# A change to a kernel

A Trainium2 kernel in Tile. Each change is traced through the code before it is run; then its result is given, and at the end why.

## The inputs

From the reference program:

~~~python
kernel_name = 'mk_adj_preln_d2_adj_512_32636e'
def setup_inputs(seed: int = 0):
    np.random.seed(seed)
    _w = jnp.asarray
    def _rec_inputs():
        import jax
        import jax.numpy as jnp
        _gk = jax.random.key(seed)
        x = 7.22e-05 + 1 * jax.random.normal(jax.random.fold_in(_gk, 1), (64, 256, 512), jnp.float32)
        _w = (1.0 + jnp.arange(256, dtype=jnp.float32)) ** -0.5
        _w = _w / _w.mean()
        _pij = jnp.clip(0.015625 * _w[:, None] * _w[None, :], 0.0, 1.0)
        _a = jax.random.uniform(jax.random.fold_in(_gk, 2), (256, 256)) < _pij
        _a = jnp.logical_or(_a, jnp.eye(256, dtype=bool))
        adj = _a.astype(jnp.int32)
        return x, adj
    x, adj = _rec_inputs()
    def _L0_gnn_setup():
        import jax, jax.numpy as jnp
        import numpy as np
        B, N, D = (8, 2048, 512)
        NEG_SLOPE = 0.2
        key = jax.random.key(seed)
        k1, k2, k3, k4, k5 = jax.random.split(key, 5)
        x = jax.random.normal(k1, (B, N, D), dtype=jnp.float32)
        adj = jax.random.randint(k2, (N, N), 0, 2, dtype=jnp.int32)
        adj = jnp.maximum(adj, jnp.eye(N, dtype=jnp.int32))
        W = jax.random.normal(k3, (D, D), dtype=jnp.float32) * (1.0 / np.sqrt(D))
        a_src = jax.random.normal(k4, (D,), dtype=jnp.float32) * (1.0 / np.sqrt(D))
        a_dst = jax.random.normal(k5, (D,), dtype=jnp.float32) * (1.0 / np.sqrt(D))
        return {'x': x, 'adj': adj, 'W': W, 'a_src': a_src, 'a_dst': a_dst}
    _L0_gnn_all = _L0_gnn_setup()
    _L0_gnn_in = {k: v for k, v in _L0_gnn_all.items() if k in ('W', 'a_src', 'a_dst', )}
    del _L0_gnn_all
    def _L1_gnn_setup():
        import jax, jax.numpy as jnp
        import numpy as np
        D_MODEL = 512
        NUM_HEADS = 8
        D_HEAD = D_MODEL // NUM_HEADS
        B, N = (4, 2048)
        key = jax.random.key(seed)
        ks = jax.random.split(key, 10)
        s = 1.0 / np.sqrt(D_MODEL)
        inp = {'h': jax.random.normal(ks[0], (B, N, D_MODEL), dtype=jnp.float32), 'adj': jax.random.randint(ks[1], (N, N), 0, 2, dtype=jnp.int32), 'Wq': jax.random.uniform(ks[2], (D_MODEL, D_MODEL), jnp.float32, -s, s), 'bq': jax.random.uniform(ks[3], (D_MODEL,), jnp.float32, -s, s), 'Wk': jax.random.uniform(ks[4], (D_MODEL, D_MODEL), jnp.float32, -s, s), 'bk': jax.random.uniform(ks[5], (D_MODEL,), jnp.float32, -s, s), 'Wv': jax.random.uniform(ks[6], (D_MODEL, D_MODEL), jnp.float32, -s, s), 'bv': jax.random.uniform(ks[7], (D_MODEL,), jnp.float32, -s, s), 'Wo': jax.random.uniform(ks[8], (D_MODEL, D_MODEL), jnp.float32, -s, s), 'bo': jax.random.uniform(ks[9], (D_MODEL,), jnp.float32, -s, s)}
        return inp
    _L1_gnn_all = _L1_gnn_setup()
    _L1_gnn_in = {k: v for k, v in _L1_gnn_all.items() if k in ('Wq', 'bq', 'Wk', 'bk', 'Wv', 'bv', 'Wo', 'bo', )}
    del _L1_gnn_all
    return {
        "x": x,
        "adj": adj,
        "L0_gnn_W": _L0_gnn_in["W"],
        "L0_gnn_a_src": _L0_gnn_in["a_src"],
        "L0_gnn_a_dst": _L0_gnn_in["a_dst"],
        "L1_gnn_Wq": _L1_gnn_in["Wq"],
        "L1_gnn_bq": _L1_gnn_in["bq"],
        "L1_gnn_Wk": _L1_gnn_in["Wk"],
        "L1_gnn_bk": _L1_gnn_in["bk"],
        "L1_gnn_Wv": _L1_gnn_in["Wv"],
        "L1_gnn_bv": _L1_gnn_in["bv"],
        "L1_gnn_Wo": _L1_gnn_in["Wo"],
        "L1_gnn_bo": _L1_gnn_in["bo"],
    }
~~~

## The kernel

This version passes the check below. Parts that the changes do not touch are left out, as marked.

~~~python
from contextlib import ExitStack
from functools import partial
import concourse.bass as bass
import concourse.tile as tile
from concourse import mybir
from concourse.masks import make_identity
from concourse._compat import with_exitstack
F32 = mybir.dt.float32
I32 = mybir.dt.int32
AF = mybir.ActivationFunctionType
ALU = mybir.AluOpType
AX = mybir.AxisListType
PSUM = bass.MemoryType.PSUM
P = 128
HEADS = 8
NEG_SLOPE = 0.2
EPS = 1e-5
MASKED = -3.0e38
FLOOR = -1.0e30
GB = 1
Q = 32
END = object()
# ... lines 23 to 40 left out
):
    nc = tc.nc
    B, N, D = x.shape
    NC = N // P
    DC = D // P
    NT = GB * NC
    TOK = NT * P
    G = B // GB
    DH = D // HEADS
    HD = D // 2
    SCALE = 1.0 / DH**0.5
    assert D == 512 and N == 256 and B % GB == 0 and DH == 64
    const = ctx.enter_context(tc.tile_pool(name="const", bufs=1))
    dram = ctx.enter_context(tc.tile_pool(name="dram", bufs=1, space=bass.MemoryType.DRAM))
    x_rows = x.rearrange("b n d -> (b n) d")
    out_rows = out.rearrange("b n d -> (b n) d")
    def load_row(src, name):
        t = const.tile([P, D], F32, tag=name, name=name)
        nc.gpsimd.dma_start(t, bass.AP(tensor=src.tensor, offset=src.offset, ap=[[0, P], [1, D]]))
        return t
    def load_col(src, name):
        t = const.tile([P, DC], F32, tag=name, name=name)
        nc.gpsimd.dma_start(t, src.rearrange("(c p) -> p c", p=P))
        return t
    ident = const.tile([P, P], F32, tag="ident", name="ident")
    make_identity(nc, ident)
    ones = const.tile([P, P], F32, tag="ones", name="ones")
    nc.gpsimd.memset(ones, 1.0)
    half = const.tile([P, 2, Q], F32, tag="half", name="half")
# ... lines 70 to 72 left out
    minus_half = const.tile([P, NT], F32, tag="minus_half", name="minus_half")
    nc.gpsimd.memset(minus_half, -0.5)
    bv_c = load_col(bv, "bv_c")
    bq_c = load_col(bq, "bq_c")
    bk_c = load_col(bk, "bk_c")
    bo_b = load_row(bo, "bo_b")
    def norm_stats(xt, nm, small):
        mv = small.tile([P, NT, 2], F32, tag="mv", name=f"mv{nm}")
        for t in range(NT):
            st = small.tile([P, 6], F32, tag="st", name=f"st{nm}_{t}")
            nc.vector.bn_stats(st, xt[:, t, :])
            nc.vector.bn_aggr(mv[:, t, :], st)
        ve = small.tile([P, NT], F32, tag="ve", name=f"ve{nm}")
        nc.vector.tensor_scalar_add(ve, mv[:, :, 1], EPS)
        rstd = small.tile([P, NT], F32, tag="rstd", name=f"rstd{nm}")
        nc.gpsimd.tensor_tensor(rstd, ve, minus_half, op=ALU.pow)
        return mv, rstd
    def project_rows(dst, hT, w_t, t):
        for c in range(DC):
            nc.tensor.matmul(
                dst, hT[:, c, t * P : (t + 1) * P], w_t[:, c, :], start=(c == 0), stop=(c == DC - 1)
            )
    def project_T(dst, hT, w_t, e):
        for c in range(DC):
            nc.tensor.matmul(
                dst, w_t[:, c, e * P : (e + 1) * P], hT[:, c, :], start=(c == 0), stop=(c == DC - 1)
            )
    flag = const.tile([1, 1], I32, tag="flag", name="flag")
    def bounded():
        weights = ctx_b.enter_context(tc.tile_pool(name="weights", bufs=1))
        big = ctx_b.enter_context(tc.tile_pool(name="big", bufs=1))
        work = ctx_b.enter_context(tc.tile_pool(name="work", bufs=1))
        small = ctx_b.enter_context(tc.tile_pool(name="small", bufs=3))
        ps_mm = ctx_b.enter_context(tc.tile_pool(name="ps_mm", bufs=6, space=PSUM))
        ps_sc = ctx_b.enter_context(tc.tile_pool(name="ps_sc", bufs=2, space=PSUM))
        def bank(shape, name):
            return ps_mm.tile(shape, F32, tag="mm", name=name)
        B11, B21, B22, T1, T2, T3, T4N = range(7)
        def load_w(src, name):
            t = weights.tile([P, DC, D], F32, tag=name, name=name)
            nc.sync.dma_start(t, src.rearrange("(c p) e -> p c e", p=P))
            return t
        def load_quarters(src, name):
            wt = weights.tile([P, 7, DC // 2, HD], F32, tag=name, name=name)
            for slot, i, j in ((B11, 0, 0), (B21, 1, 0), (B22, 1, 1), (T3, 0, 1)):
                nc.sync.dma_start(wt[:, slot, :, :], quarter_of(src, i, j))
            return wt
        def quarter_of(src, i, j):
            return src[i * HD : (i + 1) * HD, j * HD : (j + 1) * HD].rearrange(
                "(c p) e -> p c e", p=P
            )
        def combine_w(wt):
            nc.vector.tensor_sub(wt[:, T1], wt[:, T3], wt[:, B11])
            nc.vector.tensor_sub(wt[:, T2], wt[:, B22], wt[:, T1])
            nc.vector.tensor_sub(wt[:, T3], wt[:, B22], wt[:, T3])
            nc.vector.tensor_sub(wt[:, T4N], wt[:, B21], wt[:, T2])
        def combine(a, name):
            s = work.tile([P, 4, DC // 2, P], F32, tag=name[0], name="_".join(name))
            nc.vector.tensor_add(s[:, 0], a(1, 0), a(1, 1))
            nc.vector.tensor_sub(s[:, 1], s[:, 0], a(0, 0))
            nc.vector.tensor_sub(s[:, 2], a(0, 0), a(1, 0))
            nc.vector.tensor_sub(s[:, 3], a(0, 1), s[:, 1])
            return s
        def products(a, s, name, product, read):
            plan = (
                (a(0, 0), B11),
                (s[:, 1], T2),
                (a(0, 1), B21),
                (s[:, 2], T3),
                (s[:, 0], T1),
                (a(1, 1), T4N),
                (s[:, 3], B22),
            )
            for n, (left, slot) in enumerate(plan):
                ps = bank([P, D], f"{name}_{n}")
                product(ps, left, slot)
                read(n, ps)
                yield
        def add_up(n, ps, dst, s2):
            if n == 1:
                nc.vector.tensor_add(s2, dst(0, 0), ps)
            elif n == 2:
                nc.vector.tensor_add(dst(0, 0), dst(0, 0), ps)
            elif n == 3:
                nc.vector.tensor_add(dst(1, 0), s2, ps)
            elif n == 4:
                nc.vector.tensor_add(dst(1, 1), dst(1, 0), ps)
                nc.vector.tensor_add(dst(0, 1), s2, ps)
            elif n == 5:
                nc.vector.tensor_add(dst(1, 0), dst(1, 0), ps)
            elif n == 6:
                nc.vector.tensor_add(dst(0, 1), dst(0, 1), ps)
        def product_rows(wt, dst, left, slot):
            for c in range(2):
                nc.tensor.matmul(
                    dst[:, 0:HD], left[:, c, :], wt[:, slot, c, :], start=c == 0, stop=c == 1
                )
        def product_cols(wts, dst, left, slot):
            for n, wt in enumerate(wts):
                for e in range(2):
                    at = (2 * n + e) * P
                    for c in range(2):
                        nc.tensor.matmul(
                            dst[:, at : at + P], wt[:, slot, c, e * P : (e + 1) * P], left[:, c, :],
                            start=c == 0, stop=c == 1,
                        )
        xts = {}
        def load_group(g):
            xt = big.tile([P, NT, D], F32, tag="x", name=f"x_{g}", bufs=6)
            nc.sync.dma_start(
                xt, x_rows[g * TOK : (g + 1) * TOK, :].rearrange("(t p) d -> p t d", p=P)
            )
            xts[g] = xt
        w_sb = load_w(w, "w_sb")
        load_group(0)
        bias0 = weights.tile([P, 4], F32, tag="bias0", name="bias0")
        bias10 = weights.tile([P, 4], F32, tag="bias10", name="bias10")
# ... lines 190 to 194 left out
        adj_sb = work.tile([P, NC, N], I32, tag="e1", name="adj_sb", bufs=2)
        nc.gpsimd.dma_start(adj_sb, adj.rearrange("(c p) m -> p c m", p=P))
        wT = [big.tile([P, 2, D], F32, tag="h", name=f"wT_{i}", bufs=2) for i in range(2)]
# ... lines 198 to 205 left out
        for nm, col in (("src", a_src_c), ("dst", a_dst_c)):
# ... lines 207 to 215 left out
            wa[nm] = weights.tile([P, D], F32, tag=f"wa_{nm}", name=f"wa_{nm}")
            nc.vector.tensor_copy(wa[nm], pa)
        adj_f = work.tile([P, NC, N], F32, tag="em", name="adj_f", bufs=2)
        nc.vector.tensor_scalar(adj_f, adj_sb, 0.0, None, op0=ALU.not_equal)
        maskT = weights.tile([P, NC, N], F32, tag="maskT", name="maskT")
        pm = bank([P, NC, N], "pmask")
# ... lines 222 to 233 left out
        def constants():
            def whole(wt, src, nm):
                b12 = work.tile([P, DC // 2, HD], F32, tag="b12", name=f"b12_{nm}", bufs=2)
                nc.gpsimd.dma_start(b12, quarter_of(src, 0, 1))
                return ((wt[:, B11], b12), (wt[:, B21], wt[:, B22]))
# ... lines 239 to 249 left out
            ok = weights.tile([P, 2 * DC + 5], F32, tag="ok", name="ok")
            diag = weights.tile([P, P], F32, tag="diag", name="diag")
# ... lines 252 to 254 left out
            rows = weights.tile([P, 2 * DC], F32, tag="rows", name="rows")
            for j in range(2 * DC):
# ... lines 257 to 263 left out
                gm = work.tile([P, P], F32, tag="gram", name=f"gram_{j}", bufs=2)
# ... lines 265 to 268 left out
                gm = work.tile([P, P], F32, tag="gram", name=f"gram2_{j}", bufs=2)
# ... lines 270 to 273 left out
                ab = work.tile([P, P], F32, tag="gabs", name=f"gabs_{j}")
# ... lines 275 to 277 left out
            junk = work.tile([P, D], F32, tag="junk", name="junk_b")
            sq = weights.tile([P, 4], F32, tag="sq", name="sq")
            nc.vector.memset(sq, 0.0)
            for j, nm in enumerate(("src", "dst")):
                nc.vector.scalar_tensor_tensor(
                    junk, wa[nm], 1.0, wa[nm], op0=ALU.mult, op1=ALU.mult, accum_out=sq[:, j : j + 1]
                )
            for j, src in enumerate((bq, bk)):
                row = work.tile([1, D], F32, tag="b12", name=f"brow_{j}", bufs=2)
# ... lines 287 to 290 left out
                )
            nc.vector.tensor_scalar(ok[:, 2 * DC : 2 * DC + 2], sq[:, 0:2], 1.95, None, op0=ALU.is_le)
            nc.vector.tensor_scalar(ok[:, 2 * DC + 2 : 2 * DC + 4], sq[:, 2:4], 1.0, None, op0=ALU.is_le)
            yield
            big_v = weights.tile([P, 1], F32, tag="big_v", name="big_v")
            wv_q = whole(wv_sb, wvT, "v")
            svs = weights.tile([P, 2 * DC], F32, tag="svs", name="svs")
            for c in range(DC):
                for j in range(2):
                    sqv = work.tile([P, HD], F32, tag="junk", name=f"sqv_{c}_{j}")
# ... lines 301 to 304 left out
                    )
                yield
            nc.vector.tensor_reduce(big_v, svs, AX.X, ALU.add)
            nc.vector.tensor_scalar(
                ok[:, 2 * DC + 4 : 2 * DC + 5], big_v, 1.0e8, None, op0=ALU.is_le
            )
            okm = weights.tile([P, 1], F32, tag="okm", name="okm")
            nc.vector.tensor_reduce(okm, ok, AX.X, ALU.min)
            yield
            pk = bank([1, 1], "pok")
            nc.tensor.matmul(pk, okm, ones[:, 0:1], start=True, stop=True)
            nc.vector.tensor_scalar(flag, pk, P - 0.5, None, op0=ALU.is_lt)
        nodes, edges, sums0, lefts, norms, qkv, outs = {}, {}, {}, {}, {}, {}, {}
        def normalize0(g):
            xt = xts[g]
            mv, rstd = norm_stats(xt, f"0_{g}", small)
            nmr = small.tile([P, NT], F32, tag="nmr", name=f"nmr_{g}")
            nc.vector.scalar_tensor_tensor(
                nmr, mv[:, :, 0], -1.0, rstd, op0=ALU.mult, op1=ALU.mult
            )
            h = big.tile([P, NT, D], F32, tag="h", name=f"h_{g}", bufs=2)
            es = small.tile([P, NT], F32, tag="es", name=f"es_{g}")
            ed = small.tile([P, NT], F32, tag="ed", name=f"ed_{g}")
            for t in range(NT):
                nc.scalar.activation(
                    h[:, t, :], xt[:, t, :], AF.Relu, bias=nmr[:, t : t + 1], scale=rstd[:, t : t + 1]
                )
                for dst, a in ((es, "src"), (ed, "dst")):
                    junk = work.tile([P, D], F32, tag="junk", name=f"junk_{g}_{t}")
                    nc.vector.scalar_tensor_tensor(
                        junk, h[:, t, :], 1.0, wa[a], op0=ALU.mult, op1=ALU.mult,
                        accum_out=dst[:, t : t + 1],
                    )
            edl = small.tile([P, NT], F32, tag="edl", name=f"edl_{g}")
            nc.vector.tensor_scalar_mul(edl, ed, NEG_SLOPE)
            nodes[g] = h, es, ed, edl
            yield
        def weights0(g):
            h, es, ed, edl = nodes[g]
            pe = bank([P, TOK], f"pe_{g}")
            for t in range(NT):
                nc.tensor.transpose(
                    pe[:, t * P : (t + 1) * P], es[:, t : t + 1].to_broadcast([P, P]), ident
                )
            e1 = work.tile([P, NC, N], F32, tag="e1", name=f"e1_{g}", bufs=2)
            e2 = work.tile([P, NC, N], F32, tag="e2", name=f"e2_{g}")
            for m in range(NC):
                nc.scalar.activation(e1[:, m, :], pe, AF.Exp, bias=ed[:, m : m + 1])
                nc.scalar.activation(
                    e2[:, m, :], pe, AF.Exp, bias=edl[:, m : m + 1], scale=NEG_SLOPE
                )
            nc.vector.tensor_max(e1, e1, e2)
            em = work.tile([P, NC, N], F32, tag="em", name=f"em_{g}", bufs=2)
            nc.vector.tensor_mul(em, e1, maskT)
            esum = work.tile([P, N], F32, tag="esum", name=f"esum_{g}")
            nc.vector.tensor_add(esum, em[:, 0, :], em[:, 1, :])
            edges[g] = em, esum
            yield
        def aggregate0(g):
            h = nodes.pop(g)[0]
            em, esum = edges.pop(g)
            uT = big.tile([P, DC, TOK], F32, tag="uT", name=f"uT_{g}")
            for dp in range(0, DC, 2):
                pu = bank([P, 2, N], f"pu_{g}_{dp}")
                for d in range(2):
                    for m in range(NC):
                        nc.tensor.matmul(
                            pu[:, d, :],
                            h[:, m, (dp + d) * P : (dp + d + 1) * P],
                            em[:, m, :],
                            start=(m == 0),
                            stop=(m == NC - 1),
                        )
                nc.scalar.copy(uT[:, dp : dp + 2, :], pu)
                if dp == 0:
                    yield
            rs = small.tile([P, NT], F32, tag="rs", name=f"rs_{g}")
            ps = bank([P, NT], f"ps_{g}")
            for t in range(NT):
                nc.tensor.matmul(
                    ps[:, t : t + 1], esum[:, t * P : (t + 1) * P], ones[:, 0:1], start=True, stop=True
                )
            nc.vector.tensor_scalar_max(rs, ps, 1e-38)
            nc.vector.reciprocal(rs, rs)
            sums0[g] = uT, rs
            yield
        def project_half(dst, left, w_t, t, n):
            for c in (2 * n, 2 * n + 1):
                nc.tensor.matmul(
                    dst, left(c, t), w_t[:, c, :], start=(c == 0), stop=(c == DC - 1)
                )
        def transform0(g):
            xt = xts[g]
            uT, rs = sums0.pop(g)
            def left(c, t):
                return uT[:, c, t * P : (t + 1) * P]
            for t in range(NT):
                po = bank([P, D], f"po0_{g}_{t}")
                project_half(po, left, w_sb, t, 0)
                yield
                project_half(po, left, w_sb, t, 1)
                nc.vector.scalar_tensor_tensor(
                    xt[:, t, :], po, rs[:, t : t + 1], xt[:, t, :], op0=ALU.mult, op1=ALU.add
                )
                yield
        def normalize1(g):
            xt = xts[g]
            mv, rstd = norm_stats(xt, f"1_{g}", small)
            nmr = small.tile([P, NT], F32, tag="nmr1", name=f"nmr1_{g}")
            nc.vector.scalar_tensor_tensor(
                nmr, mv[:, :, 0], -1.0, rstd, op0=ALU.mult, op1=ALU.mult
            )
            norms[g] = big.tile([P, NT, D], F32, tag="xn", name=f"xn_{g}")
            for t in range(NT):
                nc.scalar.activation(
                    norms[g][:, t, :], xt[:, t, :], AF.Identity,
                    bias=nmr[:, t : t + 1], scale=rstd[:, t : t + 1],
                )
                nc.gpsimd.tensor_tensor(xt[:, t, :], xt[:, t, :], bo_b, op=ALU.add)
            yield
        def transpose1(g):
            xn = norms.pop(g)
            hT = big.tile([P, DC, TOK], F32, tag="hT", name=f"hT_{g}")
            def a(t, j):
                return hT[:, 2 * j : 2 * j + 2, t * P : (t + 1) * P]
            for t in range(NT):
                pt = bank([P, DC, P], f"pt_{g}_{t}")
                for c in range(DC):
                    nc.tensor.transpose(pt[:, c, :], xn[:, t, c * P : (c + 1) * P], ident)
                nc.scalar.activation(hT[:, :, t * P : (t + 1) * P], pt, AF.Relu)
                if t == NT - 1:
                    lefts[g] = a, combine(a, ("hs", str(g)))
                yield
        def project_qk(g):
            a, s = lefts[g]
            halves = [
                big.tile([P, 4, TOK], F32, tag=f"qk{j}", name=f"qk{j}_{g}", bufs=1 + j)
                for j in range(2)
            ]
            s2 = work.tile([P, 4, P], F32, tag="s2", name=f"s2_{g}")
            def dst(i, j):
                return halves[j][:, :, i * P : (i + 1) * P]
            def read(n, ps):
                ps = ps.rearrange("p (c n) -> p c n", c=4)
                if n == 0:
                    for c in range(4):
                        nc.scalar.activation(
                            dst(0, 0)[:, c, :], ps[:, c, :], AF.Identity, bias=bias0[:, c : c + 1]
                        )
                elif n == 4:
                    p5 = work.tile([P, 4, P], F32, tag="p5", name=f"p5_{g}")
                    for c in range(4):
                        nc.scalar.activation(
                            p5[:, c, :], ps[:, c, :], AF.Identity, bias=bias10[:, c : c + 1]
                        )
                    ps = p5
                add_up(n, ps, dst, s2)
            qkv[g] = [halves, None]
            yield from products(a, s, f"pqk_{g}", partial(product_cols, (wq_sb, wk_sb)), read)
        def project_v(g):
            a, s = lefts.pop(g)
            v = [big.tile([P, NT, HD], F32, tag=f"v{j}", name=f"v{j}_{g}") for j in range(2)]
            s2 = work.tile([P, HD], F32, tag="s2v", name=f"s2v_{g}")
            qkv[g][1] = v
            def dst(i, j):
                return v[j][:, i, :]
            def read(n, ps):
                if n == 0:
                    nc.scalar.copy(dst(0, 0), ps[:, 0:HD])
                add_up(n, ps[:, 0:HD], dst, s2)
            yield from products(a, s, f"pv_{g}", partial(product_rows, wv_sb), read)
        def attention(g):
            halves, v = qkv.pop(g)
            probs = {}
            aT = {}
            def scores(e):
                ex = work.tile([P, 2, NC, N], F32, tag="ex", name=f"ex_{g}_{e}", bufs=3)
                qk = halves[e // 2]
                psc = [ps_sc.tile([P, NC, N], F32, tag="sc", name=f"psc_{g}_{e}_{r}") for r in range(2)]
                for m in range(NC):
                    for r in range(2):
                        rows = slice(r * DH, (r + 1) * DH)
                        nc.tensor.matmul(
                            psc[r][:, m, :],
                            qk[rows, 2 + e % 2, m * P : (m + 1) * P],
                            qk[rows, e % 2, :],
                            start=True,
                            stop=True,
                        )
                for r in range(2):
                    nc.scalar.activation(ex[:, r, :, :], psc[r], AF.Exp, scale=SCALE)
                for r in range(2):
                    nc.vector.tensor_mul(ex[:, r, :, :], ex[:, r, :, :], maskT)
                sm = work.tile([P, 2, N], F32, tag="sm", name=f"sm_{g}_{e}", bufs=4)
                nc.vector.tensor_add(sm, ex[:, :, 0, :], ex[:, :, 1, :])
                probs[e] = ex, sm
            def values(e):
                pm = probs[e][0]
                pav = bank([P, N], f"pav_{g}_{e}")
                for m in range(NC):
                    for r in range(2):
                        at = (e % 2) * P + r * DH
                        nc.tensor.matmul(
                            pav[r * DH : (r + 1) * DH, :],
                            v[e // 2][:, m, at : at + DH],
                            pm[:, r, m, :],
                            start=(m == 0),
                            stop=(m == NC - 1),
                        )
                j = e // 2
                if e % 2 == 0:
                    aT[j] = work.tile([P, 2, N], F32, tag=f"aT{j}", name=f"aT{j}_{g}", bufs=2)
                nc.scalar.copy(aT[j][:, e % 2, :], pav)
            for e in range(DC):
                scores(e)
                if e:
                    values(e - 1)
                yield
            values(DC - 1)
            psm = bank([P, N], f"psm_{g}")
            for r in range(2):
                for e in range(DC):
                    nc.tensor.matmul(
                        psm[e * Q : (e + 1) * Q, :],
                        half[:, r, :],
                        probs[e][1][:, r, :],
                        start=(r == 0),
                        stop=(r == 1),
                    )
            rc = work.tile([P, N], F32, tag="rc", name=f"rc_{g}")
            nc.vector.reciprocal(rc, psm)
            rb = work.tile([P, DC, N], F32, tag="rb", name=f"rb_{g}")
            for e in range(DC):
                for r in range(2):
                    src = rc[e * Q + r * (Q // 2) : e * Q + r * (Q // 2) + 1, :]
                    nc.sync.dma_start(
                        rb[r * DH : (r + 1) * DH, e, :],
                        bass.AP(
                            tensor=src.tensor, offset=src.offset, ap=[src.ap[0], [0, DH], [1, N]]
                        ),
                    )
            outs[g] = aT, rb
            yield
        def scale(g):
            aT, rb = outs.pop(g)
            for j in range(2):
                nc.vector.tensor_mul(aT[j], aT[j], rb[:, 2 * j : 2 * j + 2, :])
            outs[g] = aT
            yield
        def output(g):
            xt = xts.pop(g)
            aT = outs.pop(g)
            def left(c, t):
                return aT[c // 2][:, c % 2, t * P : (t + 1) * P]
            for t in range(NT):
                po = bank([P, D], f"po1_{g}_{t}")
                project_half(po, left, wo_sb, t, 0)
                yield
                project_half(po, left, wo_sb, t, 1)
                nc.vector.tensor_add(xt[:, t, :], po, xt[:, t, :])
                row = (g * NT + t) * P
                nc.sync.dma_start(out_rows[row : row + P, :], xt[:, t, :])
                yield
        def load(g):
            if g:
                load_group(g)
            yield
        K, V, A, O, U = (project_qk, 0), (project_v, 0), (transform0, 1), (output, -2), (attention, -1)
        period = [
            (load, 3), (normalize0, 2),
            K, O, K, O, U, K, O, K, O, K, A, U, K, A, (weights0, 2), K, A, V, A, U,
            V, V, (normalize1, 1), (attention, 0), V, V, (aggregate0, 2), V, V, (scale, -1),
            (transpose1, 1), (aggregate0, 2), (transpose1, 1), (attention, 0),
        ]
        running = {}
        side = constants()
        for i in range(-3, G + 3):
            for n, (stage, ahead) in enumerate(period):
# ... lines 583 to 587 left out
                next(running[stage, g])
                if i > -2 and side is not None:
                    if next(side, END) is END:
                        side = None
        assert side is None
        for gen in running.values():
            assert next(gen, END) is END
    def general():
        big = ctx_g.enter_context(tc.tile_pool(name="gbig", bufs=1))
        work = ctx_g.enter_context(tc.tile_pool(name="gwork", bufs=2))
        small = ctx_g.enter_context(tc.tile_pool(name="gsmall", bufs=2))
        ps_mm = ctx_g.enter_context(tc.tile_pool(name="gps_mm", bufs=2, space=PSUM))
        ps_tr = ctx_g.enter_context(tc.tile_pool(name="gps_tr", bufs=2, space=PSUM))
        ps_sc = ctx_g.enter_context(tc.tile_pool(name="gps_sc", bufs=2, space=PSUM))
        whole = {}
        for nm, src in (("w", w), ("wq", wqT), ("wk", wkT), ("wv", wvT), ("wo", woT)):
            whole[nm] = big.tile([P, DC, D], F32, tag=f"g{nm}", name=f"g{nm}")
            nc.sync.dma_start(whole[nm], src.rearrange("(c p) e -> p c e", p=P))
        adj_sb = big.tile([P, NC, N], I32, tag="gadj", name="gadj")
        nc.gpsimd.dma_start(adj_sb, adj.rearrange("(c p) m -> p c m", p=P))
        bqs_c = big.tile([P, DC], F32, tag="gbqs", name="gbqs")
        nc.vector.tensor_scalar_mul(bqs_c, bq_c, SCALE)
        a_src_b = big.tile([P, D], F32, tag="a_src_b", name="a_src_b")
        a_dst_b = big.tile([P, D], F32, tag="a_dst_b", name="a_dst_b")
        for t, src in ((a_src_b, a_src), (a_dst_b, a_dst)):
            nc.gpsimd.dma_start(
                t, bass.AP(tensor=src.tensor, offset=src.offset, ap=[[0, P], [1, D]])
            )
        mbias = big.tile([P, NC, N], F32, tag="mbias", name="mbias")
        nc.vector.tensor_scalar(mbias, adj_sb, 0.0, MASKED, op0=ALU.is_equal, op1=ALU.mult)
        def normed_T(xt, nm):
            mv, rstd = norm_stats(xt, nm, small)
            hT = big.tile([P, DC, TOK], F32, tag="ghT", name=f"ghT{nm}")
            for t in range(NT):
                xn = work.tile([P, D], F32, tag="gxn", name=f"gxn{nm}_{t}")
# ... lines 623 to 626 left out
                pt = ps_tr.tile([P, DC, P], F32, tag="gtr", name=f"gpt{nm}_{t}")
# ... lines 628 to 631 left out
        def numerators(z, nm, floor):
            nmx = small.tile([P, 1], F32, tag="gnmx", name=f"gnmx{nm}")
            nc.vector.tensor_reduce(nmx, z, AX.X, ALU.max)
            nc.vector.tensor_scalar(nmx, nmx, FLOOR, -1.0, op0=ALU.max, op1=ALU.mult)
            pr = work.tile([P, N], F32, tag="gpr", name=f"gpr{nm}")
            sm = small.tile([P, 1], F32, tag="gsm", name=f"gsm{nm}")
# ... lines 638 to 640 left out
            rc = small.tile([P, 1], F32, tag="grc", name=f"grc{nm}")
            nc.vector.reciprocal(rc, sm)
            pp = ps_tr.tile([P, NC, P], F32, tag="gtr", name=f"gpp{nm}")
            for m in range(NC):
                nc.tensor.transpose(pp[:, m, :], pr[:, m * P : (m + 1) * P], ident)
            pT = work.tile([P, NC, P], F32, tag="gpT", name=f"gpT{nm}")
            nc.vector.tensor_copy(pT, pp)
            return pT, rc
        with tc.For_i(0, G * TOK, TOK) as at:
            xt = big.tile([P, NT, D], F32, tag="gx", name="gx")
# ... lines 651 to 654 left out
            wh = big.tile([P, NT, D], F32, tag="gwh", name="gwh")
            es = small.tile([P, NT], F32, tag="ges", name="ges")
            ed = small.tile([P, NT], F32, tag="ged", name="ged")
            for t in range(NT):
                pw = ps_mm.tile([P, D], F32, tag="gmm", name=f"gpw_{t}")
                project_rows(pw, hT, whole["w"], t)
                nc.scalar.copy(wh[:, t, :], pw)
                for dst, a in ((ed, a_dst_b), (es, a_src_b)):
                    junk = work.tile([P, D], F32, tag="gjunk", name=f"gjunk_{t}")
# ... lines 664 to 667 left out
            for b in range(GB):
                per = ps_tr.tile([P, N], F32, tag="gtr", name=f"gper_{b}")
# ... lines 670 to 674 left out
                for c in range(NC):
                    t = b * NC + c
                    z = work.tile([P, N], F32, tag="gz", name=f"gz_{t}")
# ... lines 678 to 682 left out
                    po = ps_mm.tile([P, D], F32, tag="gmm", name=f"gpo0_{t}")
# ... lines 684 to 691 left out
            qT = big.tile([P, DC, TOK], F32, tag="gqT", name="gqT")
            kT = big.tile([P, DC, TOK], F32, tag="gkT", name="gkT")
            v = big.tile([P, NT, D], F32, tag="gv", name="gv")
            for e in range(DC):
                pq = ps_mm.tile([P, TOK], F32, tag="gmm", name=f"gpq_{e}")
# ... lines 697 to 700 left out
                pk = ps_mm.tile([P, TOK], F32, tag="gmm", name=f"gpk_{e}")
                project_T(pk, hT, whole["wk"], e)
                nc.vector.tensor_scalar_add(kT[:, e, :], pk, bk_c[:, e : e + 1])
            for t in range(NT):
                pv = ps_mm.tile([P, D], F32, tag="gmm", name=f"gpv_{t}")
                project_rows(pv, hT, whole["wv"], t)
                nc.scalar.copy(v[:, t, :], pv)
            for t in range(NT):
                b, c = divmod(t, NC)
                nc.vector.tensor_add(xt[:, t, :], xt[:, t, :], bo_b)
                av = work.tile([P, D], F32, tag="gav", name=f"gav_{t}")
                for h in range(HEADS):
                    e, r = divmod(h, 2)
                    rows = slice(r * DH, (r + 1) * DH)
                    psc = ps_sc.tile([P, N], F32, tag="gsc", name=f"gpsc_{t}_{h}")
                    nc.tensor.matmul(
                        psc,
                        qT[rows, e, t * P : (t + 1) * P],
                        kT[rows, e, b * N : (b + 1) * N],
# ... lines 720 to 722 left out
                    z = work.tile([P, N], F32, tag="gz", name=f"gz1_{t}_{h}")
                    nc.vector.tensor_add(z, psc, mbias[:, c, :])
                    pT, rc = numerators(z, f"1_{t}_{h}", None)
                    pav = ps_sc.tile([P, DH], F32, tag="gav", name=f"gpav_{t}_{h}")
                    for m in range(NC):
                        nc.tensor.matmul(
                            pav,
                            pT[:, m, :],
                            v[:, b * NC + m, h * DH : (h + 1) * DH],
                            start=(m == 0),
                            stop=(m == NC - 1),
                        )
                    nc.vector.tensor_scalar_mul(av[:, h * DH : (h + 1) * DH], pav, rc)
                pa = ps_tr.tile([P, DC, P], F32, tag="gtr", name=f"gpa_{t}")
                for c in range(DC):
                    nc.tensor.transpose(pa[:, c, :], av[:, c * P : (c + 1) * P], ident)
                aT = work.tile([P, DC, P], F32, tag="gaT", name=f"gaT_{t}")
                nc.scalar.copy(aT, pa)
                po = ps_mm.tile([P, D], F32, tag="gmm", name=f"gpo1_{t}")
                project_rows(po, aT, whole["wo"], 0)
                nc.vector.tensor_add(xt[:, t, :], po, xt[:, t, :])
            nc.sync.dma_start(
                out_rows[bass.ds(at, TOK), :].rearrange("(t p) d -> p t d", p=P), xt
            )
    with ExitStack() as ctx_b:
        with tc.manual_schedule(engines={mybir.EngineType.PE}):
            bounded()
    flag_dram = dram.tile([1, 1], I32, tag="flag_dram", name="flag_dram")
    nc.sync.dma_start(flag_dram, flag)
    unproven = nc.values_load(flag_dram[0:1, 0:1], min_val=0, max_val=1)
    with tc.If(unproven > 0):
        with ExitStack() as ctx_g:
            general()
_INS = [
# ... lines 757 to 759 left out
_TRANSPOSED = {"L1_gnn_Wq", "L1_gnn_Wk", "L1_gnn_Wv", "L1_gnn_Wo"}
def kernel(**inputs):
    import numpy as _np
    import concourse.bacc as _bacc
    import concourse.tile as _tile
    from concourse import mybir as _mybir
    from concourse.bass_utils import run_bass_kernel_spmd as _run
    nc = _bacc.Bacc("TRN2", target_bir_lowering=False, num_devices=1)
    arrays, args = {}, []
    for name in _INS:
# ... lines 770 to 772 left out
        args.append(nc.dram_tensor(f"in_{name}_dram", a.shape, _mybir.dt.from_np(a.dtype), kind="ExternalInput").ap())
    shape = _np.asarray(inputs["x"]).shape
    args.append(nc.dram_tensor("out_0_dram", shape, _mybir.dt.float32, kind="ExternalOutput").ap())
    with _tile.TileContext(nc) as tc:
        kernel_body(tc, *args)
    r = _run(nc, [arrays], core_ids=[0])
    return r.results[0]["out_0_dram"]
~~~

## The check

Each version is built for the chip and then run in the instruction-level simulator with its race detector on. The run must end, and the outputs must be finite and agree with the reference within bounds. A version can fail by a data race, a semaphore race, a deadlock, NaN or inf, wrong values, a read of memory that it has not written, or a refusal by the build. The simulator fills memory that was never written with NaN and refuses most reads of bytes that still belong to an earlier tile. Tile gives a tile its slot at its first write; tiles of one tag take their slots in the order in which the code first writes them, while other ready work may be reordered; a deadlock over slots is found when the kernel is built.

## Change 1, to the kernel above

~~~diff
--- before.py
+++ after.py
@@ -76,17 +76,21 @@
     bq_c = load_col(bq, "bq_c")
     bk_c = load_col(bk, "bk_c")
     bo_b = load_row(bo, "bo_b")
-    def norm_stats(xt, nm, small):
-        mv = small.tile([P, NT, 2], F32, tag="mv", name=f"mv{nm}")
-        for t in range(NT):
-            st = small.tile([P, 6], F32, tag="st", name=f"st{nm}_{t}")
-            nc.vector.bn_stats(st, xt[:, t, :])
-            nc.vector.bn_aggr(mv[:, t, :], st)
+    def token_stats(mv, x_t, nm, small):
+        st = small.tile([P, 6], F32, tag="st", name=f"st{nm}")
+        nc.vector.bn_stats(st, x_t)
+        nc.vector.bn_aggr(mv, st)
+    def inverse_std(mv, nm, small):
         ve = small.tile([P, NT], F32, tag="ve", name=f"ve{nm}")
         nc.vector.tensor_scalar_add(ve, mv[:, :, 1], EPS)
         rstd = small.tile([P, NT], F32, tag="rstd", name=f"rstd{nm}")
         nc.gpsimd.tensor_tensor(rstd, ve, minus_half, op=ALU.pow)
-        return mv, rstd
+        return rstd
+    def norm_stats(xt, nm, small):
+        mv = small.tile([P, NT, 2], F32, tag="mv", name=f"mv{nm}")
+        for t in range(NT):
+            token_stats(mv[:, t, :], xt[:, t, :], f"{nm}_{t}", small)
+        return mv, inverse_std(mv, nm, small)
     def project_rows(dst, hT, w_t, t):
         for c in range(DC):
             nc.tensor.matmul(
@@ -103,8 +107,7 @@
         big = ctx_b.enter_context(tc.tile_pool(name="big", bufs=1))
         work = ctx_b.enter_context(tc.tile_pool(name="work", bufs=1))
         small = ctx_b.enter_context(tc.tile_pool(name="small", bufs=3))
-        ps_mm = ctx_b.enter_context(tc.tile_pool(name="ps_mm", bufs=6, space=PSUM))
-        ps_sc = ctx_b.enter_context(tc.tile_pool(name="ps_sc", bufs=2, space=PSUM))
+        ps_mm = ctx_b.enter_context(tc.tile_pool(name="ps_mm", bufs=8, space=PSUM))
         def bank(shape, name):
             return ps_mm.tile(shape, F32, tag="mm", name=name)
         B11, B21, B22, T1, T2, T3, T4N = range(7)
@@ -314,11 +317,12 @@
             pk = bank([1, 1], "pok")
             nc.tensor.matmul(pk, okm, ones[:, 0:1], start=True, stop=True)
             nc.vector.tensor_scalar(flag, pk, P - 0.5, None, op0=ALU.is_lt)
-        nodes, edges, sums0, lefts, norms, qkv, outs = {}, {}, {}, {}, {}, {}, {}
+        nodes, edges, sums0, lefts, norms, qkv, vs, outs = {}, {}, {}, {}, {}, {}, {}, {}
         def normalize0(g):
             xt = xts[g]
             mv, rstd = norm_stats(xt, f"0_{g}", small)
             nmr = small.tile([P, NT], F32, tag="nmr", name=f"nmr_{g}")
+            yield
             nc.vector.scalar_tensor_tensor(
                 nmr, mv[:, :, 0], -1.0, rstd, op0=ALU.mult, op1=ALU.mult
             )
@@ -329,6 +333,8 @@
                 nc.scalar.activation(
                     h[:, t, :], xt[:, t, :], AF.Relu, bias=nmr[:, t : t + 1], scale=rstd[:, t : t + 1]
                 )
+            yield
+            for t in range(NT):
                 for dst, a in ((es, "src"), (ed, "dst")):
                     junk = work.tile([P, D], F32, tag="junk", name=f"junk_{g}_{t}")
                     nc.vector.scalar_tensor_tensor(
@@ -353,6 +359,7 @@
                 nc.scalar.activation(
                     e2[:, m, :], pe, AF.Exp, bias=edl[:, m : m + 1], scale=NEG_SLOPE
                 )
+            yield
             nc.vector.tensor_max(e1, e1, e2)
             em = work.tile([P, NC, N], F32, tag="em", name=f"em_{g}", bufs=2)
             nc.vector.tensor_mul(em, e1, maskT)
@@ -376,14 +383,14 @@
                             stop=(m == NC - 1),
                         )
                 nc.scalar.copy(uT[:, dp : dp + 2, :], pu)
-                if dp == 0:
-                    yield
+                yield
             rs = small.tile([P, NT], F32, tag="rs", name=f"rs_{g}")
             ps = bank([P, NT], f"ps_{g}")
             for t in range(NT):
                 nc.tensor.matmul(
                     ps[:, t : t + 1], esum[:, t * P : (t + 1) * P], ones[:, 0:1], start=True, stop=True
                 )
+            yield
             nc.vector.tensor_scalar_max(rs, ps, 1e-38)
             nc.vector.reciprocal(rs, rs)
             sums0[g] = uT, rs
@@ -409,7 +416,13 @@
                 yield
         def normalize1(g):
             xt = xts[g]
-            mv, rstd = norm_stats(xt, f"1_{g}", small)
+            mv = small.tile([P, NT, 2], F32, tag="mv", name=f"mv1_{g}")
+            for t in range(NT):
+                token_stats(mv[:, t, :], xt[:, t, :], f"1_{g}_{t}", small)
+                if t == 0:
+                    yield
+            rstd = inverse_std(mv, f"1_{g}", small)
+            yield
             nmr = small.tile([P, NT], F32, tag="nmr1", name=f"nmr1_{g}")
             nc.vector.scalar_tensor_tensor(
                 nmr, mv[:, :, 0], -1.0, rstd, op0=ALU.mult, op1=ALU.mult
@@ -432,13 +445,13 @@
                 for c in range(DC):
                     nc.tensor.transpose(pt[:, c, :], xn[:, t, c * P : (c + 1) * P], ident)
                 nc.scalar.activation(hT[:, :, t * P : (t + 1) * P], pt, AF.Relu)
-                if t == NT - 1:
-                    lefts[g] = a, combine(a, ("hs", str(g)))
-                yield
+                yield
+            lefts[g] = a, combine(a, ("hs", str(g)))
+            yield
         def project_qk(g):
             a, s = lefts[g]
             halves = [
-                big.tile([P, 4, TOK], F32, tag=f"qk{j}", name=f"qk{j}_{g}", bufs=1 + j)
+                big.tile([P, 4, TOK], F32, tag=f"qk{j}", name=f"qk{j}_{g}")
                 for j in range(2)
             ]
             s2 = work.tile([P, 4, P], F32, tag="s2", name=f"s2_{g}")
@@ -459,13 +472,13 @@
                         )
                     ps = p5
                 add_up(n, ps, dst, s2)
-            qkv[g] = [halves, None]
+            qkv[g] = halves
             yield from products(a, s, f"pqk_{g}", partial(product_cols, (wq_sb, wk_sb)), read)
         def project_v(g):
             a, s = lefts.pop(g)
             v = [big.tile([P, NT, HD], F32, tag=f"v{j}", name=f"v{j}_{g}") for j in range(2)]
             s2 = work.tile([P, HD], F32, tag="s2v", name=f"s2v_{g}")
-            qkv[g][1] = v
+            vs[g] = v
             def dst(i, j):
                 return v[j][:, i, :]
             def read(n, ps):
@@ -474,60 +487,68 @@
                 add_up(n, ps[:, 0:HD], dst, s2)
             yield from products(a, s, f"pv_{g}", partial(product_rows, wv_sb), read)
         def attention(g):
-            halves, v = qkv.pop(g)
-            probs = {}
-            aT = {}
+            halves = qkv[g]
+            aT = []
+            sums = []
             def scores(e):
-                ex = work.tile([P, 2, NC, N], F32, tag="ex", name=f"ex_{g}_{e}", bufs=3)
+                ex = work.tile([P, NC, 2, N], F32, tag="ex", name=f"ex_{g}_{e}", bufs=2)
                 qk = halves[e // 2]
-                psc = [ps_sc.tile([P, NC, N], F32, tag="sc", name=f"psc_{g}_{e}_{r}") for r in range(2)]
+                psc = [bank([P, 2, N], f"psc_{g}_{e}_{m}") for m in range(NC)]
                 for m in range(NC):
                     for r in range(2):
                         rows = slice(r * DH, (r + 1) * DH)
                         nc.tensor.matmul(
-                            psc[r][:, m, :],
+                            psc[m][:, r, :],
                             qk[rows, 2 + e % 2, m * P : (m + 1) * P],
                             qk[rows, e % 2, :],
                             start=True,
                             stop=True,
                         )
-                for r in range(2):
-                    nc.scalar.activation(ex[:, r, :, :], psc[r], AF.Exp, scale=SCALE)
-                for r in range(2):
-                    nc.vector.tensor_mul(ex[:, r, :, :], ex[:, r, :, :], maskT)
+                for m in range(NC):
+                    nc.scalar.activation(ex[:, m, :, :], psc[m], AF.Exp, scale=SCALE)
+                return ex
+            def masks(e, ex):
+                for m in range(NC):
+                    nc.vector.tensor_mul(
+                        ex[:, m, :, :],
+                        ex[:, m, :, :],
+                        maskT[:, m, :].unsqueeze(1).to_broadcast([P, 2, N]),
+                    )
                 sm = work.tile([P, 2, N], F32, tag="sm", name=f"sm_{g}_{e}", bufs=4)
-                nc.vector.tensor_add(sm, ex[:, :, 0, :], ex[:, :, 1, :])
-                probs[e] = ex, sm
-            def values(e):
-                pm = probs[e][0]
-                pav = bank([P, N], f"pav_{g}_{e}")
-                for m in range(NC):
-                    for r in range(2):
-                        at = (e % 2) * P + r * DH
-                        nc.tensor.matmul(
-                            pav[r * DH : (r + 1) * DH, :],
-                            v[e // 2][:, m, at : at + DH],
-                            pm[:, r, m, :],
-                            start=(m == 0),
-                            stop=(m == NC - 1),
-                        )
-                j = e // 2
-                if e % 2 == 0:
-                    aT[j] = work.tile([P, 2, N], F32, tag=f"aT{j}", name=f"aT{j}_{g}", bufs=2)
-                nc.scalar.copy(aT[j][:, e % 2, :], pav)
-            for e in range(DC):
-                scores(e)
-                if e:
-                    values(e - 1)
-                yield
-            values(DC - 1)
+                nc.vector.tensor_add(sm, ex[:, 0, :, :], ex[:, 1, :, :])
+                return sm
+            def values(j, pair):
+                v = vs[g]
+                pav = bank([P, 2, N], f"pav_{g}_{j}")
+                for i in range(2):
+                    for m in range(NC):
+                        for r in range(2):
+                            at = i * P + r * DH
+                            nc.tensor.matmul(
+                                pav[r * DH : (r + 1) * DH, i, :],
+                                v[j][:, m, at : at + DH],
+                                pair[i][:, m, r, :],
+                                start=(m == 0),
+                                stop=(m == NC - 1),
+                            )
+                aT.append(work.tile([P, 2, N], F32, tag=f"aT{j}", name=f"aT{j}_{g}", bufs=2 - j))
+                nc.scalar.copy(aT[j], pav)
+            for j in range(2):
+                pair = [scores(2 * j + i) for i in range(2)]
+                yield
+                for i in range(2):
+                    sums.append(masks(2 * j + i, pair[i]))
+                    yield
+                values(j, pair)
+                if j == 0:
+                    yield
             psm = bank([P, N], f"psm_{g}")
             for r in range(2):
                 for e in range(DC):
                     nc.tensor.matmul(
                         psm[e * Q : (e + 1) * Q, :],
                         half[:, r, :],
-                        probs[e][1][:, r, :],
+                        sums[e][:, r, :],
                         start=(r == 0),
                         stop=(r == 1),
                     )
@@ -569,12 +590,15 @@
             if g:
                 load_group(g)
             yield
-        K, V, A, O, U = (project_qk, 0), (project_v, 0), (transform0, 1), (output, -2), (attention, -1)
+        K, V, W, O = (project_qk, 0), (project_v, 0), (transform0, 1), (output, -2)
+        N0, E0, U0, N1, X1 = (
+            (normalize0, 2), (weights0, 2), (aggregate0, 2), (normalize1, 1), (transpose1, 1)
+        )
+        A, A_OLD = (attention, 0), (attention, -1)
         period = [
-            (load, 3), (normalize0, 2),
-            K, O, K, O, U, K, O, K, O, K, A, U, K, A, (weights0, 2), K, A, V, A, U,
-            V, V, (normalize1, 1), (attention, 0), V, V, (aggregate0, 2), V, V, (scale, -1),
-            (transpose1, 1), (aggregate0, 2), (transpose1, 1), (attention, 0),
+            (load, 3), A_OLD, K, A_OLD, O, K, O, K, N0, O, K, O, N0, K, W, K, W, N1, K, N0, W, W, N1,
+            A_OLD, A, N1, A, V, A, V, E0, V, V, E0, V, U0, V, (scale, -1), V, X1, U0, X1, U0, X1, U0,
+            A, A,
         ]
         running = {}
         side = constants()
@@ -745,7 +769,11 @@
                 out_rows[bass.ds(at, TOK), :].rearrange("(t p) d -> p t d", p=P), xt
             )
     with ExitStack() as ctx_b:
-        with tc.manual_schedule(engines={mybir.EngineType.PE}):
+        engines = {
+            mybir.EngineType.PE, mybir.EngineType.DVE, mybir.EngineType.Activation,
+            mybir.EngineType.SP,
+        }
+        with tc.manual_schedule(engines=engines):
             bounded()
     flag_dram = dram.tile([1, 1], I32, tag="flag_dram", name="flag_dram")
     nc.sync.dma_start(flag_dram, flag)
~~~

### Trace

1. Hunks in order.
- H1: `norm_stats` split into `token_stats` and `inverse_std`; tags mv, st, ve, rstd unchanged.
- H2: `ps_sc` removed; `ps_mm` goes from 6 to 8 banks, tag "mm".
- H3: dict `vs`; yields added in `normalize0`, `weights0`, `aggregate0`, `normalize1`, `transpose1`.
- H4: tag qk1 goes from 2 slots to 1; `qkv[g] = halves`, `vs[g] = v`.
- H5: `attention` rewritten: `ex` is [P, NC, 2, N] with 2 slots; `psc[m][:, r, :]` replaces `psc[r][:, m, :]`; broadcast mask; `pav` [P, 2, N]; aT0 2 slots, aT1 1 slot.
- H6: new `period`.
- H7: `manual_schedule` now names PE, DVE, Activation, SP.

2. Do the yields match the entries of `period`? K 7 (7 products), V 7, O 4, W 4, N0 3, E0 2, N1 3, X1 3, scale 1. U0: two dp yields, one after `ps`, the final one = 4; four entries. Attention: j=0 gives yields 1 to 4, j=1 gives 5 to 7, the final yield is 8. `period` has A five times and A_OLD three times = 8. The closing `assert next(gen, END) is END` holds. The loop lines that create the generators and bound g are left out.

3. Are names set before use? Attention calls per group: trip g runs calls 1-5, trip g+1 runs calls 6, 7 (start) and 8 (position 24).
- Call 1 reads `qkv[g]`, set by the first K of trip g, and comes after all seven K.
- Call 4 runs `values(0)` with `vs[g]`; all seven V precede it.
- Call 8 runs `values(1)` with `vs[g]`; the dict is no longer popped, and V(g+1) starts at position 28, after it.
- `scale(g)` in trip g+1 follows call 8, which sets `outs[g]`; O(g) runs in trip g+2.
- `sums0` is set by the last U0 before W of the next trip; `lefts` by the third X1; `nodes` by the third N0 before E0; `edges` by the second E0 before U0.
- N1(g+1) call 1 reads `xt[:, 0, :]` after the second W, which finishes t=0; call 2 follows the fourth W. Each read has its writer earlier in program order.

4. Single slots, in program order for a middle trip i.
- qk0: last read by `scores(1)` in call 1 of trip i-1; rewritten by K n=0 of trip i.
- qk1 (now 1 slot): read by `scores(2)`, `scores(3)` in call 5, the last entry of trip i-1; first written by `add_up` n=4, `dst(1, 1)`, in trip i. Readers come first.
- ex (2 slots): call 1 writes ex0, ex1; call 4 `values(0)` reads both; call 5 writes ex2, ex3; call 8 reads them at position 24; call 1 of the next group is position 25. No writer precedes the release it needs.
- sm (4 slots): four per group, all read by `psm` in call 8 before the next group's `masks` at position 27.
- v0, v1: v1(i-1) read in call 8, before V(i) n=4 writes v1(i).
- aT1 (1 slot): written in call 8 of g (trip g+1, position 24), read by O(g) at positions 5 to 12 of trip g+2, before position 24 of that trip.
- aT0 (2 slots): written at the end of trip g, freed in trip g+2 position 12; aT0(g+2) is written at the end of trip g+2. Two suffice.
- rc, rb: rb(g) read by `scale` at position 38, next written one trip later.
- h (2 slots): h(i+2) lives from position 13 to the U0 calls of the same trip. x (6 slots): loaded in trip g-3, stored in trip g+2, six trips, six slots; load(g+6) opens trip g+3, after the stores on SP.
- mv, ve, rstd (3 slots): N0 allocates at position 9, N1 at 18/21; mv0 last read at 13, mv1 at 26. At most two live.
No slot cycle appears on the printed lines.

5. PSUM slots held over a yield. `pe` is read before E0's yield. `ps` is held from the third U0 to the fourth; the X1 between calls no `bank`. `po` in O and W spans one yield, with at most a few K banks between. Call 1 and call 5 take four `psc` banks each, every one read by `activation` in the same call. Fewer than 8 are held at any point. Eight tiles of one bank fill the 8 banks; `psc` [P, 2, 256] fp32 = 2048 B and `pav` [P, 2, 256] = 2048 B each fit one bank. The pool closes with `ctx_b` before `general()` opens its pools.

6. Accumulation in the new `pav`. For i=0: m=0 r=0 starts on partitions 0-63, m=0 r=1 starts on 64-127, then m=1 adds on each. The Trainium skill, page "PSUM — Partial Sum Buffer", states that a first matmul clears bits, not data, over the bank and only the quadrants written. r=0 and r=1 use different quadrants. i=1 starts after the i=0 groups are complete, so columns 0-255 keep their data. Layout for `left`: `aT[c // 2][:, c % 2, ...]` matches `aT[j][:, i, :]` with e = 2j+i. `at = i * P + r * DH` equals the old index.

7. Mask and sums. `maskT[:, m, :]` broadcast over r multiplies `ex[:, m, :, :]`; `sm = ex[:, 0] + ex[:, 1]` sums over m and leaves [P, r, N]; `sums[e][:, r, :]` and `pair[i][:, m, r, :]` index that layout correctly. The broadcast has step 0 on a free dimension; both SBUF inputs start at partition 0.

8. The score matmuls. `rows = slice(r * DH, (r + 1) * DH)`: r=0 reads operand partitions 0-63, r=1 reads 64-127, K = 64. The start partition of the operands picks the row tile, so r=0 and r=1 are different row tiles. Before: `psc[r][:, m, :]`, one PSUM tile per r, so one bank per row tile. After: `psc[m][:, r, :]`. For e=0, m=0: r=0 writes bank X, bytes 0-1023, partitions 0-127; the next PE instruction, r=1, writes bank X, bytes 1024-2047, partitions 0-127. Do the two overlap in time? The Trainium skill, page "TensorE: Matmul & The Clock Gate", states that matmuls in different row groups run concurrently, a few ns apart in start. The PSUM page states that different row tiles must not access one bank at once, that software has to synchronise them, and that such writes raise the collision error at 4 or more columns; here there are 256. Tile gives two TensorE instructions queue order only. Nothing in the code stands between the pair: the r=1 matmul reads the same `qk` tile, and no instruction of another engine sits between them. Disjoint columns do not help, since the rule is per bank × quadrant and all four quadrants are shared. This is an unsynchronised bank conflict, on every m, e and g.

9. Remaining matmuls of `attention`: `values` and `psm` contract over all 128 partitions and differ only in column tile, which may share a bank. SBUF shrinks (ex 3→2 slots, qk1 2→1, aT1 2→1). With four engines under `manual_schedule`, the orders of steps 3-5 still place each producer before its consumer; `constants` is partly left out.

10. Weighing. Counts, names, slots, accumulation and indices close on the printed lines. The one fault is step 8: two row tiles writing one PSUM bank back to back, certain on every schedule, first met at call 1 of `attention(0)`. It is expected to be reported as a PSUM bank conflict; a refusal at build for the same pair is the lesser possibility.

Verdict before the run: it fails with a data race (chance of passing: 10 in 100).

### Result

The version failed with a data race.

~~~text
PsumBankConflict: PSUM bank conflict (core 0): PE WRITE(psc_0_0_0_680) and the earlier PE WRITE(psc_0_0_0_680) both use PSUM bank 3, partitions 0-31, and nothing orders them: the earlier instruction is PE instruction #186 and engine PE is only synchronized with PE instructions through #172. PSUM collision: two Tensor Engine matmuls from different row tiles (stationary operands at SBUF partitions 0 and 64, tiling mode 64x128) write the same PSUM bank quadrant (partitions 0-127 and 0-127) without ordering. The PE array runs different row tiles of one tiling mode concurrently; on trn2 this is NRT error 1004 (PSUM_COLLISION) at 4 or more fp32 columns per matmul and silently wrong sums at 1-2 columns.
Prior Instruction I-682 :  PE Matmult out=[dt.float32@psc_0_0_0_680_set:[[512, 128], [1, 256]]] in=[dt.float32@qk0_0_486_set:[[1024, 64], [1, 256]], dt.float32@qk0_0_486_set+512:[[1024, 64], [1, 128]]] start_tensor_calc=True stop_tensor_calc=True tile_size=(64, 128) tile_position=(0, 0) 
Current Instruction I-683 :  PE Matmult out=[dt.float32@psc_0_0_0_680_set+256:[[512, 128], [1, 256]]] in=[dt.float32@qk0_0_486_set+65536:[[1024, 64], [1, 256]], dt.float32@qk0_0_486_set+66048:[[1024, 64], [1, 128]]] start_tensor_calc=True stop_tensor_calc=True tile_size=(64, 128) tile_position=(64, 0)  update:S[PE_49]+=2
~~~

## Trying a fix

Step 8 already found this fault. The message's I-682 and I-683 are the r=0 and r=1 matmuls into psc_0_0_0, at tile positions (0, 0) and (64, 0), both in PSUM bank 3. A repair can give each row tile its own PSUM tile.

~~~diff
--- before.py
+++ after.py
@@ -494,10 +494,10 @@
                 ex = work.tile([P, NC, 2, N], F32, tag="ex", name=f"ex_{g}_{e}", bufs=2)
                 qk = halves[e // 2]
-                psc = [bank([P, 2, N], f"psc_{g}_{e}_{m}") for m in range(NC)]
+                psc = [bank([P, NC, N], f"psc_{g}_{e}_{r}") for r in range(2)]
                 for m in range(NC):
                     for r in range(2):
                         rows = slice(r * DH, (r + 1) * DH)
                         nc.tensor.matmul(
-                            psc[m][:, r, :],
+                            psc[r][:, m, :],
                             qk[rows, 2 + e % 2, m * P : (m + 1) * P],
                             qk[rows, e % 2, :],
@@ -505,6 +505,6 @@
                             stop=True,
                         )
-                for m in range(NC):
-                    nc.scalar.activation(ex[:, m, :, :], psc[m], AF.Exp, scale=SCALE)
+                for r in range(2):
+                    nc.scalar.activation(ex[:, :, r, :], psc[r], AF.Exp, scale=SCALE)
                 return ex
             def masks(e, ex):
~~~

Row tile 0 now writes only `psc[0]` and row tile 64 only `psc[1]`, two live tiles in separate banks. Bank count and sizes stay the same, since NC is 2. `activation` writes `ex[:, :, r, :]`, a strided view of the same shape, so the new layout for `masks` and `values` is kept. The main remaining risk is a second fault hidden behind the first, such as a slot cycle or a conflict under the four-engine manual order; the printed order shows none. Chance of passing: 86 in 100.

The patched version passed the check.

The run confirms that with one `psc` tile per row tile the bank conflict is gone, and that the manual order builds and the values agree; the patched version was not run on a chip. The patch cures the fault. It gives up only the change's grouping of scores by m, so the first `activation` now waits for r=0 of both m. `ex`, the broadcast mask and `pair[i][:, m, r, :]` stay. No hunk of the change was tested alone.

## Why change 1 failed

Different row tiles of one tiling mode run concurrently and must not write one bank × quadrant unsynchronised, whatever the columns; the Trainium skill, page "PSUM — Partial Sum Buffer", states it. Before the change, `psc[r][:, m, :]` protected the same matmuls with one tile per row tile. By that page a chip would be harmed too (not run): such writes raise an error at 4 or more fp32 columns.

The trace in hindsight. Step 8 decided it, with the right cause, pair and partitions; step 10 placed the first occurrence in `attention(0)`.

Step 4 holds two wrong positions. N1 stands at positions 18, 23 and 26 of `period`, so its `ve` and `rstd` come at position 23, not 21, which is a W. The last read of aT0 by O(g) is at position 10, not 12, since the call at 12 reads aT1. The slot conclusions of step 4 stand.

The yield counts of step 2 and the positions 24, 25, 27, 28 and 38 recount correctly. Steps 2 to 4 rested on the left-out loop lines for the mapping of trip to group. Steps 5 and 9 rested on the partly left-out `constants`, which `next(side, END)` advances between entries and which calls `bank` too. The patched version keeps the `period`, the slot counts, the 8 banks, the `pav` groups of step 6 and the broadcast mask and sums of step 7, so those hold together in the simulator. The doubt of step 10 is settled: the build accepted the pair.

To carry over. When a change regroups PSUM outputs of matmuls whose operands start at different partitions (here 0 and 64), check that no two row tiles write one bank × quadrant with nothing to order them; a bank of its own for each row tile settles it. Disjoint columns of one bank do not separate them.
